# A change to a kernel

A Trainium2 kernel in raw Bass. Each change is traced through the code before it is run; then its result is given, and at the end why.

## The inputs

The reference program's inputs, by name, type and shape:

~~~text
r_dense_x: float32 [2048, 13]
r_sparse_x: int32 [2048, 26]
L0_rec_tables: float32 [26, 12500, 64]
L0_rec_w1: float32 [13, 8]
L0_rec_b1: float32 [8]
L0_rec_w2: float32 [8, 64]
L0_rec_b2: float32 [64]
L0_rec_tw1: float32 [1728, 16]
L0_rec_tb1: float32 [16]
L0_rec_tw2: float32 [16, 1]
L0_rec_tb2: float32 [1]
~~~

## The kernel

This version passes the check below.

~~~python
import concourse.bass as bass
from concourse import mybir
from contextlib import ExitStack
def embedding_mlp_kernel(nc, dense_x, sparse_x, tables, w1, b1, w2, b2, tw1, tb1, tw2, tb2, out):
    f32, f32r, f16, i16 = mybir.dt.float32, mybir.dt.float32r, mybir.dt.float16, mybir.dt.int16
    i32, u32 = mybir.dt.int32, mybir.dt.uint32
    ALU = mybir.AluOpType
    ACT = mybir.ActivationFunctionType
    AX = mybir.AxisListType
    P = 128
    B, DENSE = dense_x.shape
    F, CARD, D = tables.shape
    H_BOT, H_TOP = w1.shape[1], tw1.shape[1]
    TILES = B // P
    BANK = 512
    BANKS = B // BANK
    DMA = 16
    SUB = 32
    QS = P // SUB
    DBLKS = D // SUB
    T4 = 4
    TGS = TILES // T4
    UNITS = QS * H_TOP
    LAST_TG = TGS - 1
    SIDES = 2
    LOOKED_UP = 10
    GATHERED = F - LOOKED_UP
    BUFFERS = 2
    TURNED = 4
    PAIRS = [range(f, min(f + 2, GATHERED)) for f in range(0, GATHERED, 2)]
    CHUNKS = [(tg, pair) for tg in range(TGS) for pair in range(len(PAIRS))]
    RUN = 4
    BLOCK = RUN * P
    BLOCKS = CARD // BLOCK
    REST = CARD - BLOCKS * BLOCK
    H = P // H_TOP
    GROUP_BLOCKS = H // QS
    GROUP_ROWS = GROUP_BLOCKS * BLOCK
    GROUPS = -(-CARD // GROUP_ROWS)
    WHOLE = GROUPS - 1
    STEPS = LOOKED_UP * GROUPS
    PAIR = 2
    PAIRED = WHOLE // PAIR
    FIELD_PHASES = PAIRED + 1
    PHASES = LOOKED_UP * FIELD_PHASES
    HALVES = 2
    HALF = P // HALVES
    BANKS_HALF = BANKS // HALVES
    ORDER = [half * BANKS_HALF + k for k in range(BANKS_HALF) for half in range(HALVES)]
    LEAD = 2
    PART_SLOTS = LEAD + 1
    SLOTS = 3
    TURNED_TABLES = 2
    STEEP = 1024.0
    SPACE = 16
    KEY, NONE, HH, E1, DIGITS = 0, 1, 2, 3, 4
    assert GROUP_ROWS == 1024 and BLOCK == 512 and P < REST <= H * SUB
    assert WHOLE == PAIRED * PAIR and GATHERED % SIDES == 0 and BLOCKS == WHOLE * GROUP_BLOCKS and T4 * SUB == P and LOOKED_UP >= 3
    DENSE_PHASE = 3
    SIDE_CLOSED = PHASES - 2
    FIRST_PHASE, PHASE, LAST_PHASE, ADD, ISSUED, GATHER, LANDS = 13.0, 4.95, 1.8, 0.43, 5.0, 1.276, 4.5
    chunks_of_phase, taken, time = [], 0, FIRST_PHASE
    for m in range(PHASES):
        s, i = divmod(m, FIELD_PHASES)
        here = []
        while taken < len(CHUNKS) and DENSE_PHASE + 3 < m < SIDE_CLOSED and 0 < i < PAIRED and                 len(here) < (2 if s == LOOKED_UP - 1 else 1):
            tg, pair = CHUNKS[taken]
            last_gather = (tg * T4 + T4 - 1) * GATHERED + PAIRS[pair][-1] + 1
            if time < ISSUED + GATHER * last_gather + LANDS:
                break
            here.append(taken)
            taken += 1
        chunks_of_phase.append(here)
        time += (PHASE if i < PAIRED else LAST_PHASE) + ADD * len(here)
    HELD = range(taken, len(CHUNKS))
    HELD_TURNED = [HELD[0:2], HELD[2:TURNED]]
    def step_of(whole):
        return whole // WHOLE * GROUPS + whole % WHOLE
    def pairs(m):
        return m // FIELD_PHASES * PAIRED + min(m % FIELD_PHASES + 1, PAIRED)
    def first_step(m):
        return m // FIELD_PHASES * GROUPS + PAIR * (m % FIELD_PHASES)
    def columns(j):
        return j // GROUPS * WHOLE + min(j % GROUPS + 1, WHOLE)
    sparse_v = sparse_x.rearrange("(p t) f -> p (t f)", t=TILES)
    dense_v = dense_x.rearrange("(p t) k -> p t k", t=TILES)
    rows_v = tables.rearrange("f c d -> (f c) d")
    tw1_v = tw1[0:F * D, :].rearrange("(k i) u -> i k u", i=SUB)
    out_v = out.rearrange("(q n) o -> q (n o)", q=QS)
    digits_dram = nc.dram_tensor("digits_dram", [LOOKED_UP, 2, BANKS * 2 * BANK], f16, kind="Internal").ap()
    ctx = ExitStack()
    with ctx:
        def sb(name, shape, dt=f32):
            return ctx.enter_context(nc.sbuf_tensor(name, shape, dt))
        def pb(name):
            return ctx.enter_context(nc.psum_tensor(name, [P, BANK], f32))
        def sem(name):
            return ctx.enter_context(nc.semaphore(name))
        sparse_sb = sb("sparse_sb", [P, TILES * F], i32)
        first_sb = sb("first_sb", [P, F], i32)
        w1_bd = sb("w1_bd", [P, QS * H_BOT])
        b1_sb = sb("b1_sb", [QS * H_BOT, 1])
        w2T = sb("w2T", [D, H_BOT])
        w2T_all = sb("w2T_all", [D, QS, H_BOT])
        b2_sb = sb("b2_sb", [D, 1])
        tw1_dense = sb("tw1_dense", [D, H_TOP])
        w_bd = sb("w_bd", [P, F * DBLKS, UNITS])
        tb1_row = sb("tb1_row", [1, H_TOP])
        tb1_sum = sb("tb1_sum", [1, H_TOP])
        tb1_all = sb("tb1_all", [1, QS, H_TOP])
        tw2_bd = sb("tw2_bd", [UNITS, QS])
        tb2_sb = sb("tb2_sb", [QS, 1])
        dense_w = sb("dense_w", [QS * H_BOT, QS, H_TOP])
        ones_row = sb("ones_row", [1, BANK])
        ones16 = sb("ones16", [P, P], f16)
        own_j = sb("own_j", [P, SUB])
        zero = sb("zero", [P, 1])
        warm_up = sb("warm_up", [P, 1])
        field_base = sb("field_base", [P, GATHERED])
        bias = sb("bias", [P, WHOLE])
        part = sb("part", [P, 1], i32)
        part_i = sb("part_i", [P, 5], i32)
        part_f = sb("part_f", [P, 5])
        part_j1 = sb("part_j1", [P, 1])
        column = sb("column", [P, SUB])
        part_key = sb("part_key", [P, 1], i32)
        unit = sb("unit", [P, H_TOP])
        quarter = sb("quarter", [P, QS, H_TOP])
        add_h = sb("add_h", [P, QS, UNITS])
        wrap = sb("wrap", [P, TILES, GATHERED])
        wrapped = sb("wrapped", [P, TILES, GATHERED])
        row_index = sb("row_index", [P, TILES, GATHERED], i32)
        picked = sb("picked", [P, B])
        denseT = picked[:, 0:TILES * SUB]
        bottomT = picked[0:QS * H_BOT, TILES * SUB:2 * TILES * SUB]
        def of_digits(n):
            return picked[:, n * LOOKED_UP * TILES:(n + 1) * LOOKED_UP * TILES].rearrange("p (s t) -> p s t", t=TILES)
        local_wrap, local_wrapped = (of_digits(n).rearrange("p s t -> p t s") for n in range(2))
        h_whole, h_apart, h_moved = (of_digits(n) for n in range(2, 5))
        blk_q1, run_h, q0_h, above, groups_above = (of_digits(n).bitcast(i32) for n in range(5, 10))
        local = sb("local", [P, LOOKED_UP, TILES], i32)
        key_digit = sb("key_digit", [P, LOOKED_UP, TILES], i32)
        beyond = sb("beyond", [P, LOOKED_UP, TILES])
        digit_i = sb("digit_i", [P, DIGITS, LOOKED_UP, TILES], i32)
        digits = sb("digits", [P, LOOKED_UP, DIGITS, TILES], f16)
        digitsT = sb("digitsT", [P, 2, LOOKED_UP * SUB], f16)
        e_bc = sb("e_bc", [P, BANKS_HALF * BANK], f16)
        last_columns = sb("last_columns", [P, BANKS_HALF * BANK], f32r)
        row_bc = sb("row_bc", [P, BANKS, BANK], i16)
        h_bc = sb("h_bc", [P, 2, BANKS, BANK], f16)
        key = sb("key", [P, 2, B], i16)
        emb = sb("emb", [P, BUFFERS, GATHERED, T4 * D])
        embT = sb("embT", [P, TURNED, DBLKS, 2, P])
        table = sb("table", [P, 2, BLOCKS, RUN * D])
        table_end = sb("table_end", [P, 2, GROUP_BLOCKS * D])
        tableT = sb("tableT", [P, TURNED_TABLES, PAIR * GROUP_BLOCKS * RUN * D])
        own = sb("own", [P, 1 + WHOLE, P])
        spread = own[:, WHOLE - 1:1 + WHOLE, :].rearrange("p g n -> p (g n)").bitcast(f16).rearrange("p (t j) -> p t j", j=SUB)
        diff = sb("diff", [P, 2, PAIR * P])
        parts = sb("parts", [P, PART_SLOTS, 2, PAIR * P], f32r)
        onehot = sb("onehot", [P, SLOTS, B], f32r)
        picked_sum = sb("picked_sum", [P, B])
        dense_sb = picked_sum[:, 0:TILES * SUB].rearrange("p (t k) -> p t k", k=SUB)
        second_side, both_sides, active = (picked_sum[0:UNITS, n * BANK:(n + 1) * BANK] for n in range(3))
        result = picked_sum[0:QS, 3 * BANK:4 * BANK]
        held_second = picked_sum[UNITS:SIDES * UNITS, 0:P]
        hidden_ps = pb("hidden_ps")
        dense_ps = pb("dense_ps")
        looked_ps = [pb(f"looked_ps{q}") for q in range(BANKS)]
        projected_ps = [pb(f"projected_ps{k}") for k in range(2)]
        held_ps = projected_ps[(PHASES - 2) % 2]
        logits_ps = [dense_ps, looked_ps[0]]
        END_COLS = [slice(0, BANK // 2), slice(BANK // 2, BANK)]
        sparse_loaded = sem("sparse_loaded")
        first_loaded = sem("first_loaded")
        dense_loaded = sem("dense_loaded")
        weights_first = sem("weights_first")
        weights_looked = sem("weights_looked")
        weights_gathered = sem("weights_gathered")
        dense_weights = sem("dense_weights")
        head_weights = sem("head_weights")
        w_first_zeroed = sem("w_first_zeroed")
        w_zeroed = sem("w_zeroed")
        w_gathered_zeroed = sem("w_gathered_zeroed")
        dense_zeroed = sem("dense_zeroed")
        rest_zeroed = sem("rest_zeroed")
        zero_ready = sem("zero_ready")
        ones16_ready = sem("ones16_ready")
        ones_ready = sem("ones_ready")
        base_ready = sem("base_ready")
        constants = sem("constants")
        dve_step = sem("dve_step")
        index_ready = sem("index_ready")
        bias_ready = sem("bias_ready")
        spread_ready = sem("spread_ready")
        keys_in_psum = sem("keys_in_psum")
        keys_taken = sem("keys_taken")
        digits_zeroed = sem("digits_zeroed")
        first_columns = sem("first_columns")
        digits_turned = sem("digits_turned")
        digits_stored = [sem(f"digits_stored{k}") for k in range(2)]
        rows_loaded = sem("rows_loaded")
        h_loaded = [sem(f"h_loaded{k}") for k in range(2)]
        ends_loaded = sem("ends_loaded")
        key_ready = sem("key_ready")
        last_columns_ready = sem("last_columns_ready")
        early_loaded = [sem(f"early_loaded{k}") for k in range(2)]
        table_loaded = [sem(f"table_loaded{k}") for k in range(2)]
        gathered = [[sem(f"gathered{k}_{pair}") for pair in range(len(PAIRS))] for k in range(BUFFERS)]
        embT_ready = sem("embT_ready")
        chunk_added = sem("chunk_added")
        tableT_ready = sem("tableT_ready")
        projected = sem("projected")
        taken_out = sem("taken_out")
        diff_ready = sem("diff_ready")
        high_ready = sem("high_ready")
        parts_ready = sem("parts_ready")
        onehot_ready = sem("onehot_ready")
        bank_done = sem("bank_done")
        picked_ready = sem("picked_ready")
        picked_summed = sem("picked_summed")
        dense_turned = sem("dense_turned")
        dense_w_in_psum = sem("dense_w_in_psum")
        dense_w_ready = sem("dense_w_ready")
        bottom_in_psum = sem("bottom_in_psum")
        bottom_ready = sem("bottom_ready")
        add_h_zeroed = sem("add_h_zeroed")
        add_h_ready = sem("add_h_ready")
        tw2_zeroed = sem("tw2_zeroed")
        own_zeroed = sem("own_zeroed")
        second_closed = sem("second_closed")
        second_taken = sem("second_taken")
        picked_added = sem("picked_added")
        held_taken = sem("held_taken")
        held_summed = sem("held_summed")
        sides_summed = sem("sides_summed")
        active_ready = sem("active_ready")
        logits_ready = sem("logits_ready")
        result_ready = sem("result_ready")
        stored = sem("stored")
        EARLY = (2, 6)
        TABLE_LOADS = 3
        RUN_UP = 15
        STORE_PHASES = (0, 2)
        ROWS_PHASE = 1
        SUM_PHASES = (0, 1)
        LAST_COLUMNS_PHASE = 2
        KEY_PHASES = (3, 4)
        FIRST_KEY_PHASES = (4, 5)
        DENSE_WEIGHTS = 4 + 4 + 4
        HEAD_WEIGHTS = QS + 1
        def fill(n):
            return n * DMA
        def looked_weights(queue, q, fields, loaded):
            rows = slice(q * SUB, (q + 1) * SUB)
            cols = slice((GATHERED + fields[0]) * DBLKS, (GATHERED + fields[1]) * DBLKS)
            queue.dma_start(w_bd[rows, cols, q * H_TOP:(q + 1) * H_TOP], tw1_v[:, cols, :]).then_inc(loaded, DMA)
        def load_digits(queue, s, k, to, loaded):
            of = digits_dram[s:s + 1, k, 0:].to_broadcast([P, BANKS * 2 * BANK])\
                .rearrange("p (q k n) -> p q k n", q=BANKS, k=2)
            queue.dma_start(to.rearrange("p q (k n) -> p q k n", k=1), of[:, :, 0:1, :]).then_inc(loaded, DMA)
        block = ctx.enter_context(nc.Block())
        @block.sync
        def _(sp):
            def load_blocks(s, first, last, loaded):
                rows = tables[GATHERED + s]
                sp.dma_start(table[:, s % 2, first:last, :],
                             rows[first * BLOCK:last * BLOCK, :].rearrange("(q p r) d -> p q (r d)", p=P, r=RUN))\
                  .then_inc(loaded, DMA)
            def load_table(s, first=0):
                rows = tables[GATHERED + s]
                load_blocks(s, first, BLOCKS, table_loaded[s % 2])
                sp.dma_start(table_end[:, s % 2, 0:D], rows[BLOCKS * BLOCK:BLOCKS * BLOCK + P, :])\
                  .then_inc(table_loaded[s % 2], DMA)
                sp.dma_start(table_end[0:REST - P, s % 2, D:2 * D], rows[BLOCKS * BLOCK + P:CARD, :])\
                  .then_inc(table_loaded[s % 2], DMA)
            def load_h(s):
                load_digits(sp, s, 1, h_bc[:, s % 2, :, :], h_loaded[s % 2])
            def load_ends(s):
                for half in range(HALVES):
                    of = digits_dram[s:s + 1, 1, half * 2 * BANKS_HALF * BANK:(half + 1) * 2 * BANKS_HALF * BANK]\
                        .to_broadcast([HALF, 2 * BANKS_HALF * BANK]).rearrange("p (q k n) -> p q k n", k=2, n=BANK)
                    sp.dma_start(e_bc[half * HALF:(half + 1) * HALF, :].rearrange("p (q n) -> p q n", n=BANK),
                                 of[:, :, 1, :]).then_inc(ends_loaded, DMA)
            sp.dma_start(sparse_sb[:, :], sparse_v).then_inc(sparse_loaded, DMA)
            load_blocks(0, 0, EARLY[0] * GROUP_BLOCKS, early_loaded[0])
            sp.wait_ge(w_first_zeroed, 1)
            looked_weights(sp, 0, (0, 1), weights_first)
            looked_weights(sp, 1, (0, 1), weights_first)
            load_blocks(0, EARLY[0] * GROUP_BLOCKS, EARLY[1] * GROUP_BLOCKS, early_loaded[1])
            sp.wait_ge(w_zeroed, 1)
            for q in range(QS):
                looked_weights(sp, q, (1, LOOKED_UP), weights_looked)
            sp.wait_ge(dense_zeroed, 2)
            sp.dma_start(dense_sb[:, :, 0:DENSE], dense_v).then_inc(dense_loaded, DMA)
            for q in range(QS):
                sp.dma_start(w1_bd[q * SUB:q * SUB + DENSE, q * H_BOT:(q + 1) * H_BOT], w1).then_inc(dense_weights, DMA)
            sp.wait_ge(rest_zeroed, 1)
            load_table(0, EARLY[1] * GROUP_BLOCKS)
            load_table(1)
            for stored_digits in digits_stored:
                sp.wait_ge(stored_digits, DMA)
            load_ends(0)
            load_h(0)
            load_h(1)
            sp.wait_ge(w_gathered_zeroed, 1)
            for q in range(QS):
                sp.dma_start(w_bd[q * SUB:(q + 1) * SUB, 0:GATHERED * DBLKS, q * H_TOP:(q + 1) * H_TOP],
                             tw1_v[:, 0:GATHERED * DBLKS, :]).then_inc(weights_gathered, DMA)
            sp.wait_ge(tw2_zeroed, 1)
            for q in range(QS):
                sp.dma_start(tw2_bd[q * H_TOP:(q + 1) * H_TOP, q:q + 1], tw2).then_inc(head_weights, DMA)
            sp.dma_start(tb2_sb[:, :], tb2.rearrange("(p o) -> p o", p=1).to_broadcast([QS, 1])).then_inc(head_weights, DMA)
            for s in range(2, LOOKED_UP):
                sp.wait_ge(key_ready, s * BANKS)
                load_digits(sp, s, 0, row_bc[:, :, :].bitcast(f16), rows_loaded)
                sp.wait_ge(last_columns_ready, s - 1)
                load_ends(s - 1)
                sp.wait_ge(tableT_ready, (s - 1) * FIELD_PHASES)
                load_table(s)
                sp.wait_ge(picked_ready, (s - 1) * BANKS)
                load_h(s)
            sp.wait_ge(last_columns_ready, LOOKED_UP - 1)
            load_ends(LOOKED_UP - 1)
            sp.wait_ge(result_ready, 2)
            sp.dma_start(out_v, result[:, :]).then_inc(stored, DMA)
            sp.wait_ge(stored, DMA)
        @block.gpsimd
        def _(pool):
            pool.iota(part[:, :], [[0, 1]], base=0, channel_multiplier=1).then_inc(constants, 1)
            pool.iota(column[:, :], [[1, SUB]], base=0, channel_multiplier=0,
                      allow_small_or_imprecise_dtypes=True).then_inc(constants, 1)
            pool.iota(field_base[:, :], [[CARD, GATHERED]], base=0, channel_multiplier=0,
                      allow_small_or_imprecise_dtypes=True).then_inc(base_ready, 1)
            pool.iota(unit[:, :], [[1, H_TOP]], base=0, channel_multiplier=0,
                      allow_small_or_imprecise_dtypes=True).then_inc(constants, 1)
            pool.memset(digits[:, :, NONE, :], 0.0).then_inc(digits_zeroed, 1)
            pool.iota(bias[:, :], [[-int(STEEP), WHOLE]], base=int(STEEP) * (WHOLE - 1) + int(STEEP) // 2, channel_multiplier=0,
                      allow_small_or_imprecise_dtypes=True).then_inc(bias_ready, 1)
            pool.iota(quarter[:, :, :], [[1, QS], [0, H_TOP]], base=0, channel_multiplier=0,
                      allow_small_or_imprecise_dtypes=True).then_inc(constants, 1)
            pool.memset(w_bd[:, 0:GATHERED * DBLKS, :], 0.0).then_inc(w_gathered_zeroed, 1)
            pool.memset(dense_sb[:, :, :], 0.0).then_inc(dense_zeroed, 1)
            pool.memset(w1_bd[:, :], 0.0).then_inc(dense_zeroed, 1)
            for tg in range(TGS):
                for t4 in range(T4):
                    for f in range(GATHERED):
                        pair = f // 2
                        if t4 == 0 and f == PAIRS[pair][0] and tg >= BUFFERS:
                            pool.wait_ge(embT_ready, (tg - BUFFERS) * len(PAIRS) + pair + 1)
                        if tg == 0 and f == 0 and t4 < 2:
                            pool.wait_ge(index_ready, t4 + 1)
                        pool.indirect_dma_start(
                            out=emb[:, tg % BUFFERS, f, t4 * D:(t4 + 1) * D], out_offset=None, in_=rows_v,
                            in_offset=bass.IndirectOffsetOnAxis(ap=row_index[:, t4 * TGS + tg, f:f + 1].bitcast(u32), axis=0),
                        ).then_inc(gathered[tg % BUFFERS][pair], DMA)
        @block.scalar
        def _(act):
            act.dma_start(first_sb[:, :], sparse_x.rearrange("(p t) f -> p t f", t=TILES)[:, 0, :]).then_inc(first_loaded, DMA)
            act.wait_ge(zero_ready, 1)
            act.activation(warm_up[:, :], zero[:, :], ACT.Sigmoid)
            act.wait_ge(w_first_zeroed, 1)
            looked_weights(act, 2, (0, 1), weights_first)
            looked_weights(act, 3, (0, 1), weights_first)
            for q in range(QS):
                act.dma_start(b1_sb[q * H_BOT:(q + 1) * H_BOT, :], b1.rearrange("(h o) -> h o", o=1))\
                   .then_inc(dense_weights, DMA)
            act.dma_start(w2T[:, :], w2.rearrange("h d -> d h"), allow_slow_non_contiguous=True).then_inc(dense_weights, DMA)
            act.dma_start(b2_sb[:, :], b2.rearrange("(h o) -> h o", o=1)).then_inc(dense_weights, DMA)
            act.dma_start(tw1_dense[:, :], tw1[F * D:F * D + D, :]).then_inc(dense_weights, DMA)
            act.dma_start(tb1_row[:, :], tb1.rearrange("(o h) -> o h", o=1)).then_inc(dense_weights, DMA)
            def take_key(n):
                act.wait_ge(keys_in_psum, n + 1)
                act.activation(row_bc[:, ORDER[n], :], looked_ps[ORDER[n]][:, :], ACT.Copy).then_inc(keys_taken, 1)
            def columns_of(j, cols, made):
                s, g = divmod(j, GROUPS)
                act.activation(onehot[:, (s * WHOLE + g) % SLOTS, cols], key[:, s % 2, cols], ACT.Sigmoid, bias=bias[:, g:g + 1],
                               scale=-STEEP).then_inc(made, 1)
            def make_onehot(w):
                j = step_of(w)
                if w % WHOLE == 0:
                    act.wait_ge(key_ready, (w // WHOLE + 1) * BANKS)
                if w >= SLOTS:
                    act.wait_ge(bank_done, (step_of(w - SLOTS) + 1) * BANKS)
                columns_of(j, slice(0, B), onehot_ready)
            def high(m):
                if m >= PART_SLOTS:
                    act.wait_ge(bank_done, first_step(m - PART_SLOTS + 1) * BANKS)
                if m % FIELD_PHASES == PAIRED:
                    act.wait_ge(projected, m + 1)
                    act.activation(parts[0:SUB, m % PART_SLOTS, 0, 0:P], projected_ps[m % 2][0:SUB, 0:P], ACT.Copy)
                    act.activation(parts[HALF:HALF + SUB, m % PART_SLOTS, 0, 0:P], projected_ps[m % 2][0:SUB, 0:P], ACT.Copy)\
                       .then_inc(high_ready, 1)
                    return
                act.wait_ge(diff_ready, pairs(m))
                act.activation(parts[:, m % PART_SLOTS, 0, :], diff[:, pairs(m) % 2, :], ACT.Copy).then_inc(high_ready, 1)
            act.wait_ge(bias_ready, 1)
            for n, q in enumerate(ORDER):
                if n < 2:
                    take_key(2 * n)
                    take_key(2 * n + 1)
                act.wait_ge(key_ready, n + 1)
                columns_of(0, slice(q * BANK, (q + 1) * BANK), first_columns if n < BANKS - 1 else onehot_ready)
                if n == 1:
                    high(0)
            make_onehot(1)
            high(1)
            for m in range(PHASES):
                s, i = divmod(m, FIELD_PHASES)
                first = s * WHOLE + PAIR * (i + 1)
                made = [first + k for k in range(PAIR)] if i < PAIRED and first < LOOKED_UP * WHOLE else []
                if made:
                    make_onehot(made[0])
                if m + LEAD < PHASES:
                    high(m + LEAD)
                for w in made[1:]:
                    make_onehot(w)
                if m in STORE_PHASES:
                    k = STORE_PHASES.index(m)
                    act.wait_ge(digits_turned, k + 1)
                    act.dma_start(digits_dram.rearrange("s k (p j) -> p s k j", p=P)[:, :, k, :],
                                  digitsT[:, k, :].rearrange("p (s j) -> p s j", j=SUB)).then_inc(digits_stored[k], DMA)
                if m == ROWS_PHASE:
                    act.wait_ge(digits_stored[0], DMA)
                    load_digits(act, 1, 0, row_bc[:, :, :].bitcast(f16), rows_loaded)
                if m == DENSE_PHASE + 2:
                    act.wait_ge(bottom_in_psum, 1)
                    act.activation(bottomT[:, :], dense_ps[0:QS * H_BOT, :], ACT.Relu, bias=b1_sb[:, 0:1])\
                       .then_inc(bottom_ready, 1)
                if m == SIDE_CLOSED + 1:
                    act.wait_ge(second_closed, 1)
                    act.activation(second_side[:, :], hidden_ps[UNITS:SIDES * UNITS, :], ACT.Copy).then_inc(second_taken, 1)
            def active_units(n):
                act.wait_ge(sides_summed, n + 1)
                act.activation(active[:, END_COLS[n]], both_sides[:, END_COLS[n]], ACT.Relu).then_inc(active_ready, 1)
            def results(n):
                tgs = slice(END_COLS[n].start // P, END_COLS[n].stop // P)
                act.wait_ge(logits_ready, n + 1)
                act.activation(result[:, :].rearrange("p (j t g) -> p g t j", t=T4, g=TGS)[:, tgs, :, :],
                               logits_ps[n][0:QS, :].rearrange("p (g t j) -> p g t j", t=T4, g=TGS)[:, tgs, :, :],
                               ACT.Sigmoid, bias=tb2_sb[:, 0:1]).then_inc(result_ready, 1)
            act.wait_ge(chunk_added, len(CHUNKS))
            act.activation(held_second[:, :], held_ps[UNITS:SIDES * UNITS, 0:P], ACT.Copy).then_inc(held_taken, 1)
            act.wait_ge(head_weights, fill(HEAD_WEIGHTS))
            active_units(0)
            active_units(1)
            results(0)
            results(1)
        @block.vector
        def _(dve):
            done = [0]
            def link(instruction):
                done[0] += 1
                instruction.then_inc(dve_step, 1)
                dve.wait_ge(dve_step, done[0])
            dve.memset(ones16[:, :], 1.0).then_inc(ones16_ready, 1)
            dve.memset(zero[:, :], 0.0).then_inc(zero_ready, 1)
            dve.memset(w_bd[:, GATHERED * DBLKS:(GATHERED + 1) * DBLKS, :], 0.0).then_inc(w_first_zeroed, 1)
            dve.memset(w_bd[:, (GATHERED + 1) * DBLKS:, :], 0.0).then_inc(w_zeroed, 1)
            dve.memset(table_end[:, :, :], 0.0).then_inc(rest_zeroed, 1)
            dve.memset(ones_row[:, :], 1.0).then_inc(ones_ready, 1)
            dve.memset(own[:, 0, :], 0.0).then_inc(own_zeroed, 1)
            dve.memset(tw2_bd[:, :], 0.0).then_inc(tw2_zeroed, 1)
            dve.wait_ge(constants, 2)
            dve.tensor_scalar(part_i[:, 0:1], part[:, :], 5, None, ALU.logical_shift_right)
            dve.tensor_scalar(part_i[:, 1:2], part[:, :], 4, None, ALU.logical_shift_right)
            dve.tensor_scalar(part_i[:, 2:3], part[:, :], H_TOP - 1, None, ALU.bitwise_and)
            dve.tensor_scalar(part_i[:, 4:5], part[:, :], SUB - 1, None, ALU.bitwise_and)
            link(dve.tensor_scalar(part_i[:, 3:4], part[:, :], 3, None, ALU.logical_shift_right))
            link(dve.tensor_copy(part_f[:, :], part_i[:, :]))
            dve.tensor_scalar(part_key[:, :], part[:, :], float(SPACE), None, ALU.mult)
            dve.tensor_scalar(part_j1[:, :], part_f[:, 4:5], 1.0, None, ALU.add)
            dve.tensor_scalar(own_j[:, :], column[:, :], part_f[:, 4:5], None, ALU.is_equal)
            def index_rows(tiles, n, of):
                base = field_base[:, :].rearrange("p (o f) -> p o f", o=1).to_broadcast([P, n, GATHERED])
                link(dve.tensor_scalar(wrap[:, tiles, :], of, 0.0, float(CARD), ALU.is_lt, ALU.mult))
                link(dve.scalar_tensor_tensor(wrapped[:, tiles, :], of, float(-CARD), wrap[:, tiles, :], ALU.max, ALU.add))
                dve.scalar_tensor_tensor(row_index[:, tiles, :], wrapped[:, tiles, :], float(CARD - 1), base,
                                         ALU.min, ALU.add).then_inc(index_ready, 1)
            dve.wait_ge(first_loaded, DMA)
            dve.wait_ge(base_ready, 1)
            index_rows(slice(0, 1), 1, first_sb[:, 0:GATHERED].rearrange("p (t f) -> p t f", t=1))
            dve.wait_ge(sparse_loaded, DMA)
            j_i, g_i, h_end, e_i = (digit_i[:, k, :, :] for k in range(DIGITS))
            def lookup_digits(first, last):
                s = slice(first, last)
                looked = sparse_sb[:, :].rearrange("p (t f) -> p t f", f=F)[:, :, GATHERED + first:GATHERED + last]
                link(dve.tensor_scalar(local_wrap[:, :, s], looked, 0.0, float(CARD), ALU.is_lt, ALU.mult))
                link(dve.scalar_tensor_tensor(local_wrapped[:, :, s], looked, float(-CARD), local_wrap[:, :, s],
                                              ALU.max, ALU.add))
                link(dve.tensor_scalar(local[:, s, :].rearrange("p s (g t) -> p s g t", t=T4),
                                       local_wrapped[:, :, s].rearrange("p (t g) s -> p s g t", t=T4),
                                       float(CARD - 1), None, ALU.min))
                dve.tensor_scalar(blk_q1[:, s, :], local[:, s, :], 8, 3, ALU.logical_shift_right, ALU.bitwise_and)
                dve.tensor_scalar(j_i[:, s, :], local[:, s, :], 2, SUB - 1, ALU.logical_shift_right, ALU.bitwise_and)
                dve.tensor_scalar(groups_above[:, s, :], local[:, s, :], float(WHOLE * GROUP_ROWS), float(SPACE),
                                  ALU.is_ge, ALU.mult)
                link(dve.tensor_scalar(g_i[:, s, :], local[:, s, :], 10, None, ALU.logical_shift_right))
                dve.scalar_tensor_tensor(above[:, s, :], blk_q1[:, s, :], float(SUB * SPACE), groups_above[:, s, :],
                                         ALU.mult, ALU.add)
                link(dve.scalar_tensor_tensor(key_digit[:, s, :], j_i[:, s, :], float(SPACE), g_i[:, s, :],
                                              ALU.mult, ALU.subtract))
                link(dve.scalar_tensor_tensor(digits[:, s, KEY, :].bitcast(i16), key_digit[:, s, :], float(WHOLE - 1),
                                              above[:, s, :], ALU.add, ALU.add))
            def whole_h():
                dve.tensor_scalar(run_h[:, :, :], local[:, :, :], RUN - 1, 1, ALU.bitwise_and, ALU.logical_shift_left)
                link(dve.tensor_scalar(q0_h[:, :, :], local[:, :, :], 7, 1, ALU.logical_shift_right, ALU.bitwise_and))
                link(dve.tensor_tensor(h_whole[:, :, :], run_h[:, :, :], q0_h[:, :, :], ALU.add))
            def other_digits():
                dve.tensor_scalar(beyond[:, :, :], local[:, :, :], float(WHOLE * GROUP_ROWS), None, ALU.is_ge)
                dve.tensor_scalar(e_i, local[:, :, :], SUB - 1, None, ALU.bitwise_and)
                link(dve.tensor_scalar(h_end, local[:, :, :], 5, H - 1, ALU.logical_shift_right, ALU.bitwise_and))
                link(dve.tensor_tensor(h_apart[:, :, :], h_end, h_whole[:, :, :], ALU.subtract))
                link(dve.tensor_tensor(h_moved[:, :, :], h_apart[:, :, :], beyond[:, :, :], ALU.mult))
            def end_digits():
                dve.tensor_tensor(digits[:, :, HH, :], h_moved[:, :, :], h_whole[:, :, :], ALU.add)
                link(dve.scalar_tensor_tensor(digits[:, :, E1, :], e_i, 1.0, beyond[:, :, :], ALU.add, ALU.mult))
            def turn_digits(k):
                dve.wait_ge(digits_zeroed, 1)
                dve.transpose(digitsT[:, k, :].rearrange("p (s j) -> p s j", j=SUB),
                              digits[:, :, 2 * k:2 * (k + 1), :].rearrange("p s k t -> p s (k t)")).then_inc(digits_turned, 1)
            def other_constants():
                dve.wait_ge(constants, 4)
                dve.memset(add_h[:, :, :], 0.0).then_inc(add_h_zeroed, 1)
                dve.wait_ge(add_h_zeroed, 1)
                for q in range(QS):
                    dve.tensor_scalar(add_h[:, q, q * H_TOP:(q + 1) * H_TOP], unit[:, :], part_f[:, 2:3], None, ALU.is_equal)\
                       .then_inc(add_h_ready, 1)
            def spread_keys():
                dve.tensor_tensor(spread[:, :, :],
                                  digits[:, 0, KEY, :].bitcast(i16).rearrange("p (t o) -> p t o", o=1).to_broadcast([P, TILES, SUB]),
                                  own_j[:, :].rearrange("p (o j) -> p o j", o=1).to_broadcast([P, TILES, SUB]),
                                  ALU.mult).then_inc(spread_ready, 1)
            def key_of(s, q):
                dve.tensor_scalar(key[:, s % 2, q * BANK:(q + 1) * BANK], row_bc[:, q, :], part_key[:, 0:1], None,
                                  ALU.bitwise_xor).then_inc(key_ready, 1)
            def first_key(n):
                dve.wait_ge(keys_taken, n + 1)
                key_of(0, ORDER[n])
            def make_key(s, q):
                if q == 0:
                    dve.wait_ge(rows_loaded, fill(s))
                    if s >= 2:
                        dve.wait_ge(onehot_ready, (s - 1) * WHOLE)
                key_of(s, q)
            def make_last_columns(s):
                dve.wait_ge(ends_loaded, fill(HALVES * (s + 1)))
                if s:
                    dve.wait_ge(bank_done, s * GROUPS * BANKS)
                dve.tensor_scalar(last_columns[:, :], e_bc[:, :], part_j1[:, 0:1], None, ALU.is_equal)\
                   .then_inc(last_columns_ready, 1)
            def turn_table(m):
                s, i = divmod(m, FIELD_PHASES)
                if s == 0 and i * PAIR in (0, EARLY[0]):
                    dve.wait_ge(early_loaded[0 if i == 0 else 1], DMA)
                elif i == 0 or (s == 0 and i * PAIR == EARLY[1]):
                    dve.wait_ge(table_loaded[s % 2], fill(TABLE_LOADS * (s // 2 + 1)))
                if m >= TURNED_TABLES:
                    dve.wait_ge(projected, m - TURNED_TABLES + 1)
                if i == PAIRED:
                    turned, rows = tableT[:, m % TURNED_TABLES, 0:GROUP_BLOCKS * D], table_end[:, s % 2, :]
                else:
                    first = i * PAIR * GROUP_BLOCKS
                    turned = tableT[:, m % TURNED_TABLES, :].rearrange("p (d k i) -> p d k i", d=DBLKS, i=SUB)
                    rows = table[:, s % 2, first:first + PAIR * GROUP_BLOCKS, :].rearrange("p q (r d i) -> p d (q r) i", r=RUN, d=DBLKS)
                dve.transpose(turned, rows).then_inc(tableT_ready, 1)
            def take(m):
                i = m % FIELD_PHASES
                if i < PAIRED:
                    dve.wait_ge(projected, m + 1)
                    dve.transpose(own[:, 1 + PAIR * i:1 + PAIR * (i + 1), :].rearrange("p g (r h) -> p (g r) h", r=RUN),
                                  projected_ps[m % 2][:, 0:PAIR * P].rearrange("p (r j) -> p r j", r=PAIR * RUN)).then_inc(taken_out, 1)
            def difference(m):
                i = m % FIELD_PHASES
                if i < PAIRED:
                    dve.wait_ge(taken_out, pairs(m))
                    dve.wait_ge(own_zeroed, 1)
                    dve.tensor_tensor(diff[:, pairs(m) % 2, :].rearrange("p (g n) -> p g n", g=PAIR),
                                      own[:, 1 + PAIR * i:1 + PAIR * (i + 1), :], own[:, PAIR * i:PAIR * (i + 1), :],
                                      ALU.subtract).then_inc(diff_ready, 1)
            def low(m):
                dve.wait_ge(high_ready, m + 1)
                if m % FIELD_PHASES == PAIRED:
                    for half in range(HALVES):
                        last = dve.tensor_tensor(parts[half * HALF + SUB:(half + 1) * HALF, m % PART_SLOTS, 0, 0:P],
                                                 projected_ps[m % 2][0:SUB, 0:P], parts[0:SUB, m % PART_SLOTS, 0, 0:P], ALU.subtract)
                    last.then_inc(parts_ready, 1)
                    return
                dve.wait_ge(diff_ready, pairs(m))
                dve.tensor_tensor(parts[:, m % PART_SLOTS, 1, :], diff[:, pairs(m) % 2, :], parts[:, m % PART_SLOTS, 0, :], ALU.subtract)\
                   .then_inc(parts_ready, 1)
            def pick(s, n):
                q = ORDER[n]
                cols = slice(q * BANK, (q + 1) * BANK)
                if n == 0:
                    dve.wait_ge(h_loaded[s % 2], fill(s // 2 + 1))
                    if s >= 2:
                        dve.wait_ge(picked_summed, (s - 1) * BANKS)
                dve.wait_ge(bank_done, ((s + 1) * GROUPS - 1) * BANKS + n + 1)
                dve.scalar_tensor_tensor((picked if s else picked_sum)[:, cols], h_bc[:, s % 2, q, :], part_f[:, 1:2],
                                         looked_ps[q][:, :], ALU.is_equal, ALU.mult).then_inc(picked_ready, 1)
            def sum_picked(s, n):
                cols = slice(ORDER[n] * BANK, (ORDER[n] + 1) * BANK)
                dve.wait_ge(picked_ready, s * BANKS + n + 1)
                dve.tensor_tensor(picked_sum[:, cols], picked_sum[:, cols], picked[:, cols], ALU.add)\
                   .then_inc(picked_summed, 1)
            def turn_chunk(n):
                tg, pair = CHUNKS[n]
                fields = PAIRS[pair]
                dve.wait_ge(gathered[tg % BUFFERS][pair], fill(T4 * len(fields) * (tg // BUFFERS + 1)))
                if n >= TURNED:
                    dve.wait_ge(chunk_added, n - TURNED + 1)
                rows = emb[:, tg % BUFFERS, fields[0]:fields[-1] + 1, :]
                dve.transpose(embT[:, n % TURNED, :, 0:len(fields), :].rearrange("p d e (t j) -> p d (e t) j", j=SUB),
                              rows.rearrange("p e (t d i) -> p d (e t) i", d=DBLKS, i=SUB)).then_inc(embT_ready, 1)
            def dense_part_w():
                dve.wait_ge(dense_w_in_psum, 1)
                dve.scalar_tensor_tensor(dense_w[:, :, :], quarter[0:QS * H_BOT, :, :], part_f[0:QS * H_BOT, 3:4],
                                         dense_ps[0:QS * H_BOT, 0:H_TOP].rearrange("p (o h) -> p o h", o=1)
                                         .to_broadcast([QS * H_BOT, QS, H_TOP]), ALU.is_equal, ALU.mult)
                link(dve.tensor_tensor(tb1_sum[:, :], tb1_row[:, :], dense_ps[0:1, H_TOP:2 * H_TOP], ALU.add))
                dve.tensor_copy(tb1_all[:, :, :], tb1_sum[:, :].rearrange("p (o h) -> p o h", o=1)
                                .to_broadcast([1, QS, H_TOP])).then_inc(dense_w_ready, 1)
            lookup_digits(0, 1)
            spread_keys()
            turn_table(0)
            first_key(0)
            first_key(1)
            take(0)
            difference(0)
            first_key(2)
            first_key(3)
            low(0)
            turn_table(1)
            index_rows(slice(1, TILES), TILES - 1,
                       sparse_sb[:, :].rearrange("p (t f) -> p t f", f=F)[:, 1:TILES, 0:GATHERED])
            lookup_digits(1, LOOKED_UP)
            take(1)
            difference(1)
            turn_table(2)
            low(1)
            for m in range(PHASES):
                s, i = divmod(m, FIELD_PHASES)
                if m + LEAD + 1 < PHASES:
                    turn_table(m + LEAD + 1)
                if m + LEAD < PHASES:
                    take(m + LEAD)
                if i == PAIRED and s < LOOKED_UP - 1:
                    for n in range(BANKS):
                        pick(s, n)
                if m + LEAD < PHASES:
                    difference(m + LEAD)
                if m == 0:
                    turn_digits(0)
                    whole_h()
                if m == 1:
                    other_digits()
                if m == 2:
                    end_digits()
                    turn_digits(1)
                if m == 3:
                    other_constants()
                if m == DENSE_PHASE:
                    dve.wait_ge(dense_weights, fill(DENSE_WEIGHTS))
                    dve.tensor_copy(w2T_all[:, :, :], w2T[:, :].rearrange("p (o h) -> p o h", o=1)
                                    .to_broadcast([D, QS, H_BOT])).then_inc(dense_turned, 1)
                    dve.wait_ge(dense_loaded, DMA)
                    dve.transpose(denseT[:, :].rearrange("p (g t k) -> p g t k", g=TGS, t=T4),
                                  dense_sb[:, :, :].rearrange("p (t g) k -> p g t k", t=T4)).then_inc(dense_turned, 1)
                if m == DENSE_PHASE + 1:
                    dense_part_w()
                if i == (LAST_COLUMNS_PHASE if s else PAIRED - 1):
                    make_last_columns(s)
                if s >= 2 and i in SUM_PHASES:
                    for n in range(PAIR * i, PAIR * (i + 1)):
                        sum_picked(s - 1, n)
                key_phases = KEY_PHASES if s else FIRST_KEY_PHASES
                if s + 1 < LOOKED_UP and i in key_phases:
                    for q in range(2 * (i - key_phases[0]), 2 * (i - key_phases[0]) + 2):
                        make_key(s + 1, q)
                for n in chunks_of_phase[m] if m < SIDE_CLOSED else HELD_TURNED[m - SIDE_CLOSED]:
                    turn_chunk(n)
                if m + LEAD < PHASES:
                    low(m + LEAD)
            for n in range(BANKS):
                pick(LOOKED_UP - 1, n)
            for n in HELD[TURNED:]:
                turn_chunk(n)
            dve.wait_ge(second_taken, 1)
            dve.wait_ge(chunk_added, len(CHUNKS))
            last_cols = slice(LAST_TG * P, BANK)
            dve.tensor_tensor(second_side[:, last_cols], held_ps[0:UNITS, 0:P], second_side[:, last_cols], ALU.add)               .then_inc(held_summed, 1)
            dve.wait_ge(held_taken, 1)
            dve.wait_ge(held_summed, 1)
            dve.tensor_tensor(second_side[:, last_cols], held_second[:, :], second_side[:, last_cols], ALU.add)\
               .then_inc(held_summed, 1)
            dve.wait_ge(picked_added, BANKS)
            for cols in END_COLS:
                if cols.stop == BANK:
                    dve.wait_ge(held_summed, 2)
                dve.tensor_tensor(both_sides[:, cols], hidden_ps[0:UNITS, cols], second_side[:, cols], ALU.add)                   .then_inc(sides_summed, 1)
        @block.tensor
        def _(pe):
            def hidden(side, cols):
                return hidden_ps[side * UNITS:(side + 1) * UNITS, cols]
            def run_up():
                pe.wait_ge(ones16_ready, 1)
                for _ in range(RUN_UP):
                    pe.matmul(looked_ps[BANKS - 1][:, :], ones16[:, :],
                              ones16[:, :].rearrange("p (o n) -> p o n", o=1).to_broadcast([P, BANK // P, P]),
                              start=True, stop=True)
            def spread_keys(n):
                q = ORDER[n]
                rows = slice(q * SUB, (q + 1) * SUB)
                pe.wait_ge(spread_ready, 1)
                pe.matmul(looked_ps[q][:, :], ones16[rows, :], spread[rows, :, :].rearrange("p t j -> p (t j)"),
                          start=True, stop=True).then_inc(keys_in_psum, 1)
            def project(m):
                s, i = divmod(m, FIELD_PHASES)
                if m == 0:
                    pe.wait_ge(weights_first, fill(QS))
                if m == FIELD_PHASES:
                    pe.wait_ge(weights_looked, fill(QS))
                pe.wait_ge(tableT_ready, m + 1)
                if m >= 2 and (m - 2) % FIELD_PHASES == PAIRED:
                    pe.wait_ge(parts_ready, m - 1)
                elif m >= 2:
                    pe.wait_ge(taken_out, pairs(m - 2))
                if i == PAIRED:
                    turned = tableT[:, m % TURNED_TABLES, 0:GROUP_BLOCKS * D].rearrange("p (b d n) -> p d b n", d=DBLKS, b=GROUP_BLOCKS)
                    for b in range(GROUP_BLOCKS):
                        for d in range(DBLKS):
                            last = pe.matmul(projected_ps[m % 2][0:SUB, b * UNITS:(b + 1) * UNITS], turned[:, d, b, :],
                                             w_bd[:, (GATHERED + s) * DBLKS + d, :], start=d == 0, stop=d == DBLKS - 1)
                else:
                    turned = tableT[:, m % TURNED_TABLES, :].rearrange("p (d g b n) -> p d b g n", d=DBLKS, g=PAIR, b=GROUP_BLOCKS)
                    for d in range(DBLKS):
                        for b in range(GROUP_BLOCKS):
                            last = pe.matmul(projected_ps[m % 2][b * UNITS:(b + 1) * UNITS, 0:PAIR * P],
                                             w_bd[:, (GATHERED + s) * DBLKS + d, :], turned[:, d, b, :, :],
                                             start=d == 0, stop=d == DBLKS - 1)
                last.then_inc(projected, 1)
            def look_up(j):
                s, g = divmod(j, GROUPS)
                m, k = s * FIELD_PHASES + g // PAIR, g % PAIR
                if j:
                    pe.wait_ge(onehot_ready, columns(j))
                pe.wait_ge(parts_ready, m + 1)
                for n, q in enumerate(ORDER):
                    if j == 0 and n < BANKS - 1:
                        pe.wait_ge(first_columns, n + 1)
                    elif j == 0:
                        pe.wait_ge(onehot_ready, 1)
                    if g == 0 and s:
                        pe.wait_ge(picked_ready, (s - 1) * BANKS + n + 1)
                    for part in range(2):
                        last = pe.matmul(looked_ps[q][:, :], parts[:, m % PART_SLOTS, part, k * P:(k + 1) * P],
                                         onehot[:, (s * WHOLE + g) % SLOTS, q * BANK:(q + 1) * BANK],
                                         start=g == 0 and part == 0, stop=False)
                    last.then_inc(bank_done, 1)
            def look_up_last(m):
                s = m // FIELD_PHASES
                pe.wait_ge(last_columns_ready, s + 1)
                pe.wait_ge(parts_ready, m + 1)
                for q in ORDER:
                    half, k = divmod(q, BANKS_HALF)
                    rows = slice(half * HALF, (half + 1) * HALF)
                    pe.matmul(looked_ps[q][:, :], parts[rows, m % PART_SLOTS, 0, 0:P],
                              last_columns[rows, k * BANK:(k + 1) * BANK], start=False, stop=True)\
                      .then_inc(bank_done, 1)
            def add_held(n):
                tg, pair = CHUNKS[n]
                pe.wait_ge(embT_ready, n + 1)
                for d in range(DBLKS):
                    for k, f in enumerate(PAIRS[pair]):
                        last = pe.matmul(held_ps[k * UNITS:(k + 1) * UNITS, 0:P], w_bd[:, f * DBLKS + d, :], embT[:, n % TURNED, d, k, :],
                                         start=n == HELD[0] and d == 0, stop=n == HELD[-1] and d == DBLKS - 1)
                last.then_inc(chunk_added, 1)
            def add_chunk(n):
                tg, pair = CHUNKS[n]
                if n == 0:
                    pe.wait_ge(weights_gathered, fill(QS))
                pe.wait_ge(embT_ready, n + 1)
                for d in range(DBLKS):
                    for k, f in enumerate(PAIRS[pair]):
                        last = pe.matmul(hidden(k, slice(tg * P, (tg + 1) * P)), w_bd[:, f * DBLKS + d, :],
                                         embT[:, n % TURNED, d, k, :], start=False, stop=False)
                last.then_inc(chunk_added, 1)
            def dense_w_parts():
                pe.wait_ge(dense_turned, 1)
                pe.wait_ge(dense_weights, fill(DENSE_WEIGHTS))
                pe.matmul(dense_ps[0:QS * H_BOT, 0:H_TOP], w2T_all[:, :, :].rearrange("p q h -> p (q h)"),
                          tw1_dense[:, :], start=True, stop=True)
                pe.matmul(dense_ps[0:1, H_TOP:2 * H_TOP], b2_sb[:, :], tw1_dense[:, :], start=True, stop=True)\
                  .then_inc(dense_w_in_psum, 1)
            def dense_bottom():
                pe.wait_ge(dense_turned, 2)
                pe.wait_ge(dense_w_ready, 1)
                pe.matmul(dense_ps[0:QS * H_BOT, :], w1_bd[:, :], denseT[:, :], start=True, stop=True)\
                  .then_inc(bottom_in_psum, 1)
            def dense_top():
                pe.wait_ge(ones_ready, 1)
                pe.wait_ge(bottom_ready, 1)
                pe.matmul(hidden(0, slice(0, BANK)), dense_w[:, :, :].rearrange("p q h -> p (q h)"), bottomT[:, :],
                          start=True, stop=False)
                pe.matmul(hidden(1, slice(0, BANK)), tb1_all[:, :, :].rearrange("p q h -> p (q h)"), ones_row[:, :],
                          start=True, stop=False)
            def add_picked_sum():
                pe.wait_ge(add_h_ready, QS)
                pe.wait_ge(picked_summed, (LOOKED_UP - 2) * BANKS)
                for n, q in enumerate(ORDER):
                    last = pe.matmul(hidden(n % SIDES, slice(0, BANK)), add_h[:, q, :], picked_sum[:, q * BANK:(q + 1) * BANK],
                                     start=False, stop=n == BANKS - 1)
                last.then_inc(second_closed, 1)
            def add_picked(n):
                q = ORDER[n]
                pe.wait_ge(picked_ready, (LOOKED_UP - 1) * BANKS + n + 1)
                pe.matmul(hidden(0, slice(0, BANK)), add_h[:, q, :], picked[:, q * BANK:(q + 1) * BANK],
                          start=False, stop=n == BANKS - 1).then_inc(picked_added, 1)
            def weigh(n):
                pe.wait_ge(active_ready, n + 1)
                pe.wait_ge(head_weights, fill(HEAD_WEIGHTS))
                pe.matmul(logits_ps[n][0:QS, END_COLS[n]], tw2_bd[:, :], active[:, END_COLS[n]], start=True, stop=True)                  .then_inc(logits_ready, 1)
            run_up()
            for n in range(BANKS):
                spread_keys(n)
            project(0)
            waiting = []
            for m in range(PHASES):
                i = m % FIELD_PHASES
                if 0 < m < PHASES - LEAD:
                    project(m + LEAD)
                for n in waiting:
                    add_chunk(n)
                waiting = chunks_of_phase[m]
                if m == SIDE_CLOSED:
                    add_picked_sum()
                if i == PAIRED:
                    look_up_last(m)
                else:
                    look_up(first_step(m))
                    if m == 0:
                        project(1)
                    look_up(first_step(m) + 1)
                    if m == 0:
                        project(LEAD)
                if m == DENSE_PHASE:
                    dense_w_parts()
                if m == DENSE_PHASE + 1:
                    dense_bottom()
                if m == DENSE_PHASE + 3:
                    dense_top()
            for n in HELD[0:2]:
                add_held(n)
            for n in range(BANKS):
                add_picked(n)
                for chunk in HELD[2 + n:3 + n] if n < BANKS - 1 else HELD[2 + n:]:
                    add_held(chunk)
            weigh(0)
            weigh(1)
_INS = ["r_dense_x", "r_sparse_x"] + ["L0_rec_" + n for n in
        ("tables", "w1", "b1", "w2", "b2", "tw1", "tb1", "tw2", "tb2")]
def kernel(**inputs):
    import numpy as _np
    import concourse.bacc as _bacc
    from concourse import mybir as _mybir
    from concourse.bass_utils import run_bass_kernel_spmd as _run
    nc = _bacc.Bacc("TRN2", target_bir_lowering=False, num_devices=1)
    arrays, args = {}, []
    for name in _INS:
        a = _np.ascontiguousarray(inputs[name])
        arrays[f"in_{name}"] = a
        args.append(nc.dram_tensor(f"in_{name}", a.shape, _mybir.dt.from_np(a.dtype), kind="ExternalInput").ap())
    out_shape = (inputs["r_dense_x"].shape[0], inputs["L0_rec_tw2"].shape[1])
    out = nc.dram_tensor("out", out_shape, _mybir.dt.float32, kind="ExternalOutput").ap()
    embedding_mlp_kernel(nc, *args, out)
    r = _run(nc, [arrays], core_ids=[0])
    return r.results[0]["out"]
~~~

## The check

Each version is built for the chip and then run in the instruction-level simulator with its race detector on. The run must end, and the outputs must be finite and agree with the reference within bounds. A version can fail by a data race, a semaphore race, a deadlock, NaN or inf, wrong values, a read of memory that it has not written, or a refusal by the build. The simulator fills memory that was never written with NaN and refuses most reads of bytes that still belong to an earlier tile.

## Change 1, to the kernel above

~~~diff
--- before.py
+++ after.py
@@ -163,7 +163,7 @@
         dense_sb = picked_sum[:, 0:TILES * SUB].rearrange("p (t k) -> p t k", k=SUB)
         second_side, both_sides, active = (picked_sum[0:UNITS, n * BANK:(n + 1) * BANK] for n in range(3))
         result = picked_sum[0:QS, 3 * BANK:4 * BANK]
-        held_second = picked_sum[UNITS:SIDES * UNITS, 0:P]
+        held_second = both_sides[:, 0:P]
         hidden_ps = pb("hidden_ps")
         dense_ps = pb("dense_ps")
         looked_ps = [pb(f"looked_ps{q}") for q in range(BANKS)]
@@ -513,7 +513,7 @@
                 link(dve.tensor_tensor(h_apart[:, :, :], h_end, h_whole[:, :, :], ALU.subtract))
                 link(dve.tensor_tensor(h_moved[:, :, :], h_apart[:, :, :], beyond[:, :, :], ALU.mult))
             def end_digits():
-                dve.tensor_tensor(digits[:, :, HH, :], h_moved[:, :, :], h_whole[:, :, :], ALU.add)
+                link(dve.tensor_tensor(digits[:, :, HH, :], h_moved[:, :, :], h_whole[:, :, :], ALU.add))
                 link(dve.scalar_tensor_tensor(digits[:, :, E1, :], e_i, 1.0, beyond[:, :, :], ALU.add, ALU.mult))
             def turn_digits(k):
                 dve.wait_ge(digits_zeroed, 1)
~~~

### Trace

1. Hunk 1 renames the bytes behind `held_second`. They were `picked_sum[UNITS:SIDES * UNITS, 0:P]` and are now `both_sides[:, 0:P]`. Hunk 2 wraps the first `tensor_tensor` of `end_digits` in `link`, which touches `dve_step`, the counter `done[0]` and `digits[:, :, HH, :]`.

2. Numbers. `GROUP_ROWS == 1024` and `BLOCK == 512` give GROUP_BLOCKS 2, H 8, H_TOP 16 and UNITS 64. With eight PSUM banks used by hidden, dense, looked and two projected, BANKS is 4, so B = 2048, TILES = 16 and TGS = 4. `both_sides` is `picked_sum[0:64, 512:1024]`. The old `held_second` was partitions 64-127, columns 0-127; the new one is partitions 0-63, columns 512-639. Its shape [64, 128] is unchanged.

3. Hunk 2: does the count stay consistent? `link` adds 1 to `done[0]`, attaches one increment to `dve_step` and waits for the new total. Every use of `dve_step` goes through `link`, on the vector queue. The instruction had no other `then_inc`. The next link waits for one more. The wait only adds order on an instruction whose inputs `h_moved` and `h_whole` are already complete, so no cycle arises.

4. Legality of the new write: `act.activation(held_second, held_ps[UNITS:SIDES * UNITS, 0:P], ACT.Copy)` reads PSUM partitions 64-127 and writes SBUF partitions 0-63. The `second_side` copy from `hidden_ps[UNITS:SIDES * UNITS, :]` has the same form, with both starts on quadrant boundaries. The DVE add then takes `second_side` and `held_second`, both starting at partition 0. The Trainium skill's VectorE page warns of hangs when two SBUF inputs start in different quadrants; the new placement removes such a pair.

5. Who used `picked_sum[0:64, 512:640]` before ACT writes it? Writers are `pick(0, n)` and `sum_picked(1..8, n)`, the latter 8 x 4 = 32 increments of `picked_summed`. `add_picked_sum` waits `picked_summed` for (10 - 2) * 4 = 32, reads all four column blocks, and its last matmul raises `second_closed`. ACT waits `second_closed` at m == SIDE_CLOSED + 1, before reaching the held copy. Matmuls complete in program order, so all four reads are over. `pick(9, n)` writes `picked`, another tensor. Early `dense_sb` covers columns 0-511 only. These accesses are ordered.

6. Overlap with the other views: `second_side` is columns 0-511, `active` 1024-1535 and `result` 1536-2047. None meets 512-639. Only `both_sides` itself does.

7. Does the DVE read of `held_second` see ACT's data? The vector queue has `dve.wait_ge(held_taken, 1)` and `dve.wait_ge(held_summed, 1)` before the second add. The read follows the write, and the in-place `second_side` input is complete.

8. Can `both_sides` be written before ACT's write or before the DVE read? END_COLS[0] is 0-255, which covers all 128 held columns. The write comes after `wait_ge(held_taken, 1)` on the same queue, so the write-after-write with ACT is closed. The write-after-read is DVE against DVE: the second held add reads `both_sides[:, 0:128]`, then after `wait_ge(picked_added, 4)` the first sum writes `both_sides[:, 0:256]`. The wait `held_summed >= 2` stands only for `cols.stop == BANK`, the second trip, so no semaphore orders this pair.

9. Is that pair a hazard? The VectorE queue is strict FIFO, and the skill puts a pipeline flush after each DVE operation. What it measures as stale is a read after an earlier write. Here the earlier instruction only reads the bytes, and the later one writes them after its own pipeline latency, so the value cannot be lost. Whether a detector treats same-engine reads as open until completion is not stated; a residual risk remains.

10. Values on the first trip: `hidden_ps[0:64, 0:256] + second_side[:, 0:256]` does not read `last_cols` 384-511 nor the held bytes. The second trip waits `held_summed` for 2 and reads the finished 384-511. `active_units(0)` waits `sides_summed` 1, so ACT reads real sums and no held remainder.

11. Deadlock: no wait was removed, and the one added is met by its own preceding instruction.

12. Weighing: values, legality and cross-engine order all hold. The riskiest access is the first-trip write of `both_sides[:, 0:256]` over held data just read, closed by DVE queue order for a write after a read, with ACT's write closed by `dve.wait_ge(held_taken, 1)`. The forecast is a pass, with a data race report on that pair as the main alternative.

Verdict before the run: it passes the check (chance of passing: 74 in 100).

### Result

The version failed with a data race.

~~~text
RaceCondition: Single-core race (core 0)
WRITE(picked_sum) without proper synchronization with prior op READ(picked_sum) which is DVE instruction #492, but this WRITE is only synchronized with DVE instructions through #491.
Prior Instruction I-2615 : DVE TensorTensor wait:S[held_summed]>=1 out=[dt.float32@picked_sum_set+384:[[2048, 64], [1, 128]]] in=[dt.float32@picked_sum_set+512:[[2048, 64], [1, 128]], dt.float32@picked_sum_set+384:[[2048, 64], [1, 128]]] op=AluOpType.add  update:S[held_summed]++1
Current Instruction I-2617 : DVE TensorTensor wait:S[picked_added]>=4 out=[dt.float32@picked_sum_set+512:[[2048, 64], [1, 256]]] in=[dt.float32@hidden_ps_set:[[512, 64], [1, 256]], dt.float32@picked_sum_set:[[2048, 64], [1, 256]]] op=AluOpType.add  update:S[sides_summed]++1
~~~

## Trying a fix

Step 8 found the pair: I-2615 (DVE #492) reads `picked_sum` columns 512-639 and I-2617 writes 512-767 after only `picked_added >= 4`. Step 9's queue-order argument does not satisfy the check. The first sum must also wait for `held_summed` to reach 2.

~~~diff
--- before.py
+++ after.py
@@ -696,7 +696,6 @@
                .then_inc(held_summed, 1)
             dve.wait_ge(picked_added, BANKS)
+            dve.wait_ge(held_summed, 2)
             for cols in END_COLS:
-                if cols.stop == BANK:
-                    dve.wait_ge(held_summed, 2)
                 dve.tensor_tensor(both_sides[:, cols], hidden_ps[0:UNITS, cols], second_side[:, cols], ALU.add)                   .then_inc(sides_summed, 1)
         @block.tensor
~~~

The second held add raises `held_summed` to 2 on completion, so the hoisted wait orders its read before both sums. Both increments come from earlier DVE instructions, and neither depends on a sum, so no deadlock arises and no count changes. The second sum keeps its ordering because the wait precedes the loop. The remaining risk is another conflict over the moved bytes, but `second_closed` and `held_taken` order the earlier reads and ACT's write. Chance of passing: 95 in 100.

The patched version passed the check.

The run confirms that waiting for `held_summed` at 2 before both sums passes; the patched version was not run on a chip. The patch cures the fault by ordering the write after the read. The cause's "must also wait" is too strong: keeping `held_second` clear of columns 512-767 would also remove the pair.

## Why change 1 failed

The deciding rule comes from the message: the checker does not accept VectorE queue order even for a write after a read. Before the change, `held_second` lay on partitions 64 to 127, away from `both_sides`.

Harm on a chip is not run and unclear. The Trainium skill's VectorE page measures stale reads after writes, while this pair is a write after a read, and it adds that an op that is not held starts earlier.

The trace in hindsight. Step 8 found the exact pair and said correctly that "no semaphore orders this pair". Step 9 then closed it with "so the value cannot be lost", and step 12 rested on "DVE queue order for a write after a read". The forecast of a pass took that order to be enough for the race detector, although step 9 left the detector's rule open as a residual risk and step 12 named a data race on that pair as the main alternative. Step 9 also cited the flush after each operation without the page's caveat that an op that is not held starts earlier, so its certainty about the hardware had no full support.

The printed code pointed the other way. `difference` waits on `taken_out`, `low` waits on `diff_ready`, and the second held add waits on `held_summed` for 1, all for the vector engine's own increments. Those cases are reads after writes, so they hint at the need rather than prove it for a write after a read. A closer case is `pick`: for `s >= 2` it waits on `picked_summed`, raised by the vector engine's own `sum_picked`, before it overwrites the `picked` columns that `sum_picked` read. The trace did not compare the pair with it.

The recounted numbers in steps 2, 5 and 6 hold. Step 3's `link` change played no part in the failure, and the patched version passes with it in place.

To carry over. When a scratch view is moved onto a buffer that the same engine later overwrites, whole or in pieces, check that a wait covers the last read's increment before the first write that overlaps the view; this checker does not accept VectorE queue order for a write after a read.
